# Reordering each pipeline step on the scalar, vector and tensor engines so that scores, row maxima and exponentials come ahead of the transposes and their high and low parts, with the waits of the two output sums split

A Trainium2 kernel in raw Bass, reviewed for correctness before it was run.

## The reference

~~~python
import numpy as np
import jax
import jax.numpy as jnp
def _softmax(x, axis=-1):
    return jax.nn.softmax(x, axis=axis)
def _gelu(x):
    return jax.nn.gelu(x, approximate=True)
def _silu(x):
    return jax.nn.silu(x)
def _sigmoid(x):
    return jax.nn.sigmoid(x)
def _layernorm(x, axis=-1, eps=1e-05):
    m = jnp.mean(x, axis=axis, keepdims=True)
    v = jnp.var(x, axis=axis, keepdims=True)
    return (x - m) / jnp.sqrt(v + eps)
def _scatter_add(tgt, idx, src, axis=0):
    return tgt.at[idx].add(src)
def _segment_sum(src, seg, n):
    return jax.ops.segment_sum(src, seg, n)
kernel_name = 'mk_conv_seq_d1_conv_nchw256_r2_31b3e3'
def setup_inputs(seed: int=0):
    np.random.seed(seed)
    _w = jnp.asarray
    def _rec_inputs():
        import jax
        import jax.numpy as jnp
        _gk = jax.random.key(seed)
        x = 7.22e-05 + 1 * jax.random.normal(jax.random.fold_in(_gk, 1), (8, 128, 32, 32), jnp.float32)
        return x
    x = _rec_inputs()
    def _L0_conv_setup():
        import jax, jax.numpy as jnp
        import numpy as np
        BN_EPS = 1e-05
        key = jax.random.key(seed)
        ks = jax.random.split(key, 8)
        B, C, H, W = (8, 128, 32, 32)
        Ci = 64
        s_in = 1.0 / np.sqrt(C)
        s_int = 1.0 / np.sqrt(Ci)
        return {'x': jax.random.normal(ks[0], (B, C, H, W), jnp.float32), 'w_g': jax.random.normal(ks[1], (Ci, C), jnp.float32) * s_in, 'b_g': jnp.zeros((Ci,), jnp.float32), 'w_theta': jax.random.normal(ks[2], (Ci, C), jnp.float32) * s_in, 'b_theta': jnp.zeros((Ci,), jnp.float32), 'w_phi': jax.random.normal(ks[3], (Ci, C), jnp.float32) * s_in, 'b_phi': jnp.zeros((Ci,), jnp.float32), 'w_out': jax.random.normal(ks[4], (C, Ci), jnp.float32) * s_int, 'b_out': jnp.zeros((C,), jnp.float32), 'bn_gamma': jnp.ones((C,), jnp.float32), 'bn_beta': jnp.zeros((C,), jnp.float32), 'bn_mean': jnp.zeros((C,), jnp.float32), 'bn_var': jnp.ones((C,), jnp.float32)}
    _L0_conv_all = _L0_conv_setup()
    _L0_conv_in = {k: v for k, v in _L0_conv_all.items() if k in ('w_g', 'b_g', 'w_theta', 'b_theta', 'w_phi', 'b_phi', 'w_out', 'b_out', 'bn_gamma', 'bn_beta', 'bn_mean', 'bn_var')}
    del _L0_conv_all
    return {'x': x, 'L0_conv_w_g': _L0_conv_in['w_g'], 'L0_conv_b_g': _L0_conv_in['b_g'], 'L0_conv_w_theta': _L0_conv_in['w_theta'], 'L0_conv_b_theta': _L0_conv_in['b_theta'], 'L0_conv_w_phi': _L0_conv_in['w_phi'], 'L0_conv_b_phi': _L0_conv_in['b_phi'], 'L0_conv_w_out': _L0_conv_in['w_out'], 'L0_conv_b_out': _L0_conv_in['b_out'], 'L0_conv_bn_gamma': _L0_conv_in['bn_gamma'], 'L0_conv_bn_beta': _L0_conv_in['bn_beta'], 'L0_conv_bn_mean': _L0_conv_in['bn_mean'], 'L0_conv_bn_var': _L0_conv_in['bn_var']}
def reference(x, L0_conv_w_g, L0_conv_b_g, L0_conv_w_theta, L0_conv_b_theta, L0_conv_w_phi, L0_conv_b_phi, L0_conv_w_out, L0_conv_b_out, L0_conv_bn_gamma, L0_conv_bn_beta, L0_conv_bn_mean, L0_conv_bn_var):
    import jax
    import jax.numpy as jnp
    def _L0_conv_ref(x, w_g, b_g, w_theta, b_theta, w_phi, b_phi, w_out, b_out, bn_gamma, bn_beta, bn_mean, bn_var):
        import jax, jax.numpy as jnp
        import numpy as np
        BN_EPS = 1e-05
        B, C, H, W = x.shape
        Ci = w_g.shape[0]
        N = H * W
        g = (jnp.einsum('bchw,oc->bhwo', x, w_g) + b_g).reshape(B, N, Ci)
        theta = (jnp.einsum('bchw,oc->bhwo', x, w_theta) + b_theta).reshape(B, N, Ci)
        phi = (jnp.einsum('bchw,oc->bohw', x, w_phi) + b_phi[:, None, None]).reshape(B, Ci, N)
        att = jax.nn.softmax(jnp.einsum('bnc,bcm->bnm', theta, phi), axis=-1)
        y = jnp.einsum('bnm,bmc->bnc', att, g).reshape(B, H, W, Ci)
        out = jnp.einsum('bhwc,oc->bohw', y, w_out) + b_out[:, None, None]
        inv = bn_gamma / jnp.sqrt(bn_var + BN_EPS)
        out = out * inv[:, None, None] + (bn_beta - bn_mean * inv)[:, None, None]
        return x + out
    def _gn(v, G=32, eps=1e-05):
        B_, C_, H_, W_ = v.shape
        g = v.reshape(B_, G, C_ // G, H_, W_)
        m = jnp.mean(g, axis=(2, 3, 4), keepdims=True)
        s = jnp.var(g, axis=(2, 3, 4), keepdims=True)
        return ((g - m) / jnp.sqrt(s + eps)).reshape(v.shape)
    def _ln_c(v, eps=1e-06):
        m = jnp.mean(v, axis=1, keepdims=True)
        s = jnp.var(v, axis=1, keepdims=True)
        return (v - m) / jnp.sqrt(s + eps)
    def _ln_t(v, eps=1e-05):
        m = jnp.mean(v, axis=-1, keepdims=True)
        s = jnp.var(v, axis=-1, keepdims=True)
        return (v - m) / jnp.sqrt(s + eps)
    def _to_tokens(v):
        B_, C_, H_, W_ = v.shape
        return v.reshape(B_, C_, H_ * W_).transpose(0, 2, 1)
    def _from_tokens(t, like):
        B_, C_, H_, W_ = like.shape
        return t.transpose(0, 2, 1).reshape(B_, C_, H_, W_)
    x = _L0_conv_ref(x, L0_conv_w_g, L0_conv_b_g, L0_conv_w_theta, L0_conv_b_theta, L0_conv_w_phi, L0_conv_b_phi, L0_conv_w_out, L0_conv_b_out, L0_conv_bn_gamma, L0_conv_bn_beta, L0_conv_bn_mean, L0_conv_bn_var)
    return x
_drawn_inputs = setup_inputs
def setup_inputs(seed=0):
    import zlib
    import numpy as np
    out = dict(_drawn_inputs(seed))
    spreads = {'L0_conv_b_g': (0.0, 0.1),
     'L0_conv_b_theta': (0.0, 0.1),
     'L0_conv_b_phi': (0.0, 0.1),
     'L0_conv_b_out': (0.0, 0.1),
     'L0_conv_bn_gamma': (1.0, 0.2),
     'L0_conv_bn_beta': (0.0, 0.1),
     'L0_conv_bn_mean': (0.0, 0.1),
     'L0_conv_bn_var': (1.0, 0.2)}
    factors = {}
    for name, (base, spread) in spreads.items():
        noise = np.random.default_rng([zlib.crc32(name.encode()), seed]).standard_normal(out[name].shape)
        drawn = base * np.exp(spread * noise) if base else spread * noise
        out[name] = jnp.asarray(drawn.astype(out[name].dtype))
    for name, factor in factors.items():
        out[name] = (out[name] * factor).astype(out[name].dtype)
    return out
~~~

## The kernel before

This version passed the check below.

Parts that the change does not touch are left out, as marked.

~~~python
def build_nonlocal_attention(nc, x, w_tp_t, w_g_t, w_out_t, channel_vectors, out):
    import math
    from contextlib import ExitStack
    import concourse.bass as bass
    from concourse import mybir
    F32 = mybir.dt.float32
    F32R = mybir.dt.float32r
    F16 = mybir.dt.float16
    ALU = mybir.AluOpType
    ACT = mybir.ActivationFunctionType
    AX = mybir.AxisListType
    B, C, H, W = x.shape
    N = H * W
    CI = w_g_t.shape[1]
    P = 128
    BANK = 512
    EPS = 1e-5
    PROB_SCALE = 2.0 ** 15
    G_TOP = 2.0 ** 14
    G_LEAST = 1e-30
    MT = N // P
    TILES = B * MT
    HALF_TILES = BANK // P
    HALVES = TILES // HALF_TILES
    PER_IMAGE = N // BANK
    STEPS = 2 * MT
    LAG = 4
    STACKS = 6
    PROB_RING = 4
    WARM_UP = 6
    BY_DMA = (1, 5, 7)
    BY_PE = tuple(place for place in range(MT) if place not in BY_DMA)
    IN_HALF = tuple(tuple(place % HALF_TILES for place in BY_DMA if place // HALF_TILES == part)
                    for part in range(PER_IMAGE))
    LOG_SCALE = math.log(PROB_SCALE)
    LAST_HALF = TILES - HALF_TILES
    LAST_PIECES = (slice(0, BANK - P), slice(BANK - P, BANK))
# ... lines 38 to 41 left out
    with ExitStack() as ctx:
        def sbuf(name, shape, dt):
            return ctx.enter_context(nc.sbuf_tensor(name, shape, dt))
        def psum(name, shape, dt=F32):
            return ctx.enter_context(nc.psum_tensor(name, shape, dt))
        def sem(name):
            return ctx.enter_context(nc.semaphore(name))
# ... lines 49 to 58 left out
        BIAS_TP, BIAS_TT, BIAS_PP, B_OUT, GAMMA, BETA, MEAN, VAR = (vec[:, i:i + 1] for i in range(8))
        VAR_EPS, STD, RSTD, INV, MEAN_INV, BETA_SHIFT, BIAS_SUM, SHIFT = (bn[:, i:i + 1] for i in range(8))
# ... lines 61 to 85 left out
        inv_row = [nc.dram_tensor(f"inv_row{i}", (BANK,), F32).ap() for i in range(2)]
# ... lines 87 to 154 left out
        block = ctx.enter_context(nc.Block())
        def tile_at(it, k):
            return it * STEPS + k
        def half_at(it, k):
            return it * (STEPS // HALF_TILES) + k // HALF_TILES
        def image_at(it, k):
            return it * (STEPS // MT) + k // MT
        def exists(index, count):
            return not isinstance(index, int) or 0 <= index < count
        def wait(eng, semaphore, value):
# ... lines 165 to 168 left out
        def in_last_half(t):
            return isinstance(t, int) and t >= LAST_HALF
        def by_dma(it, k):
            return k % MT in BY_DMA and not in_last_half(tile_at(it, k))
        def counted(it, k, places):
            before = sum(place < k % MT for place in places)
            return it * (STEPS // MT * len(places)) + k // MT * len(places) + before
        def flip_at(it, k):
            if in_last_half(tile_at(it, k)):
                return counted(0, LAST_HALF, BY_PE) + tile_at(it, k) - LAST_HALF
# ... lines 179 to 181 left out
        def moved_each(k):
            return 16 * len(IN_HALF[ring_of(k)])
        def moved_by(it, k):
            return it * (STEPS // MT * moved_each(k)) + (k // MT + 1) * moved_each(k)
        def ring_of(k):
            return k // HALF_TILES % 2
        def is_first(image):
            return isinstance(image, int) and image == 0
        def run_steps(eng, step, head=MT):
            turns = (TILES - head - MT) // STEPS
            for k in range(head):
# ... lines 193 to 196 left out
            for k in range(head, TILES - turns * STEPS + LAG):
                step(turns, k)
        @block.sync
        def _(sp):
            def load_x(b, r):
                for c in range(PER_IMAGE):
                    cols = slice(c * BANK, (c + 1) * BANK)
                    src = x_v[:, b, cols] if isinstance(b, int) else x_v[:, bass.ds(b, 1), cols]
                    sp.dma_start(x_in[r][:, cols], src).then_inc(x_arrived[r][c], 16)
# ... lines 206 to 210 left out
            def store(it, k):
                h = half_at(it, k)
                if not exists(h, HALVES):
                    return
                part = (k // HALF_TILES) % PER_IMAGE
                ring = (k // MT) % 2
                sp.wait_ge(result_ready, h + 1)
                cols = slice(part * BANK, (part + 1) * BANK)
                dst = out_v[:, image_at(it, k), cols] if isinstance(h, int) else \
                    out_v[:, bass.ds(image_at(it, k), 1), cols]
                sp.dma_start(dst, resid[ring][:, cols]).then_inc(stored[ring], 16)
            def restack(target, to, source, start, r):
                sp.dma_start(target[to:to + CI, :].bitcast(F32),
                             source[start:start + CI, :].bitcast(F32)).then_inc(stacked[r], 16)
            def turn_hi(t):
                if t < 0 or not by_dma(0, t):
                    return
                ring, slot = ring_of(t), t % HALF_TILES
                wait(sp, y_ready, t // HALF_TILES - 1)
                sp.wait_ge(p_hi_ready, move_at(0, t) + 1)
                sp.dma_start_transpose(pt_hi[ring][:, :, slot * P:(slot + 1) * P],
                                       p_hi[t % MT][:, :]).then_inc(hi_moved[ring], 16)
            def turn_lo(t):
                if t < 0 or not by_dma(0, t):
                    return
                ring, slot = ring_of(t), t % HALF_TILES
                sp.wait_ge(p_lo_ready, move_at(0, t) + 1)
                sp.dma_start_transpose(pt_lo[ring][:, :, slot * P:(slot + 1) * P],
                                       p_lo[t % MT][:, :]).then_inc(lo_moved[ring], 16)
            def inv_to_row(h):
                if not 0 <= h < HALVES - 1:
                    return
                at = h * HALF_TILES % STEPS
# ... lines 244 to 247 left out
            def inv_to_all(h):
                if not 0 <= h < HALVES - 1:
                    return
                sp.wait_ge(inv_in_row, 16 * (h + 1))
# ... lines 252 to 254 left out
            def image(it, k):
                b, r = image_at(it, k), (k // MT) % 2
                store(it, k - 2 * MT + HALF_TILES)
                inv_to_row(2 * b - 1)
                turn_hi(MT * b - 1)
                turn_lo(MT * b - 1)
                if exists(b + 2, B):
                    sp.wait_ge(g_ready, b + 1)
                    sp.wait_ge(resid_ready, b + 1)
                    load_x(b + 2, r)
                inv_to_all(2 * b - 1)
                if exists(b + 1, B):
                    sp.wait_ge(hi_ready, b + 1)
                    restack(theta_hl[1 - r], 0, hi, 0, 1 - r)
# ... lines 269 to 286 left out
            for n, piece in enumerate(LAST_PIECES):
                sp.wait_ge(result_ready, HALVES + n)
                cols = slice(N - BANK + piece.start, N - BANK + piece.stop)
                sp.dma_start(out_v[:, B - 1, cols], resid[1][:, cols]).then_inc(stored[1], 16)
            sp.wait_ge(stored[0], 16 * HALVES // 2)
            sp.wait_ge(stored[1], 16 * (HALVES // 2 + 1))
        @block.gpsimd
        def _(pool):
# ... lines 295 to 299 left out
            def hold(semaphore, value):
                if not isinstance(value, int):
                    pool.reg_mov(level, value)
                    pool.wait_ge(ident_ready, 1)
                    pool.wait_ge(semaphore, level)
                elif value > 0:
                    pool.wait_ge(semaphore, value)
            def step(it, k):
                b, j, r = image_at(it, k), k % MT, k // MT % 2
                if j == 2 and exists(b + 1, B):
                    hold(proj_out, 2 * b + 2)
                    if not is_first(b):
                        hold(stacked[r], it * 16 * STACKS + 16 * STACKS * ((k // MT + 1) // 2))
                    nc.gpsimd.tensor_scalar(out=hi[:, :], in0=qk[:, :], scalar1=1.0, scalar2=0.0,
                                            op0=ALU.mult, op1=ALU.add).then_inc(hi_ready, 1)
                    hold(hi_ready, b + 1)
                    for c in range(PER_IMAGE):
                        cols = slice(c * BANK, (c + 1) * BANK)
                        nc.gpsimd.tensor_tensor(lo[:, cols], qk[:, cols], hi[:, cols].bitcast(F32),
                                                ALU.subtract).then_inc(lo_ready, 1)
                t = tile_at(it, k - 1)
                if in_last_half(t) and t < TILES:
                    p = probs[(k - 1) % PROB_RING]
                    at = (k - 1) % STEPS
                    hold(inv_sum_ready, HALVES - 1 + t - LAST_HALF + 1)
                    nc.gpsimd.tensor_scalar(out=p[:, :], in0=p[:, :], scalar1=inv_sum[:, at:at + 1],
                                            scalar2=1.0, op0=ALU.mult, op1=ALU.mult).then_inc(probs_scaled, 1)
                if exists(t, TILES) and by_dma(it, k - 1):
                    ring = ring_of(k - 1)
                    p, high, low = probs[(k - 1) % PROB_RING], p_hi[(k - 1) % MT], p_lo[(k - 1) % MT]
                    hold(probs_ready, t + 1)
                    hold(hi_moved[ring], moved_by(it, k - 1) - moved_each(k - 1))
                    nc.gpsimd.tensor_scalar(out=high[:, :], in0=p[:, :], scalar1=1.0, scalar2=0.0,
                                            op0=ALU.mult, op1=ALU.add).then_inc(p_hi_ready, 1)
                    hold(p_hi_ready, move_at(it, k - 1) + 1)
                    hold(lo_moved[ring], moved_by(it, k - 1) - moved_each(k - 1))
                    nc.gpsimd.tensor_tensor(low[:, :], p[:, :], high[:, :],
                                            ALU.subtract).then_inc(p_lo_ready, 1)
                if j == 3 and exists(b, B) and not is_first(b):
                    hold(g_factor_ready, b + 1)
                    nc.gpsimd.tensor_scalar(out=g_parts[r][:, :, 0:CI], in0=g_raw[r][:, :, :],
                                            scalar1=g_factor[:, r:r + 1], scalar2=1.0,
                                            op0=ALU.mult, op1=ALU.mult).then_inc(g_hi_ready, 1)
                    nc.gpsimd.tensor_scalar(out=g_scaled[:, :, :], in0=g_raw[r][:, :, :],
                                            scalar1=g_factor[:, r:r + 1], scalar2=1.0,
                                            op0=ALU.mult, op1=ALU.mult).then_inc(g_scaled_ready, 1)
                if j == 3 and exists(b, B) and not is_first(b):
                    hold(g_hi_ready, b + 1)
                    hold(g_scaled_ready, b)
                    nc.gpsimd.tensor_tensor(g_parts[r][:, :, CI:2 * CI], g_scaled[:, :, :],
                                            g_parts[r][:, :, 0:CI], ALU.subtract).then_inc(g_split, 1)
                if j == 5 and exists(b + 2, B):
                    hold(g_ready, b + 2)
                    split_x(it * 16 + 16 * (k // STEPS + 2), r, 0)
                    split_x(b + 2, r, 1)
                if j == 7 and exists(b + 2, B):
                    split_x(b + 2, r, 2)
                if j == 1 and exists(b, B):
                    hold(shift_ready, 1)
                    for c in range(PER_IMAGE):
# ... lines 360 to 363 left out
            def split_x(count, r, part):
# ... lines 365 to 369 left out
                else:
                    cols = slice((part - 1) * BANK, part * BANK)
                    hold(x_hi_ready, count)
                    nc.gpsimd.tensor_tensor(x_lo[:, cols], x_in[r][:, cols], x_hi[:, cols].bitcast(F32),
# ... lines 374 to 383 left out
            split_x(1, 1, 2)
            run_steps(pool, step, head=STEPS)
        @block.scalar
        def _(act):
# ... lines 388 to 407 left out
            def high_parts(it, k):
                t = tile_at(it, k - 2)
                if exists(t, TILES) and not by_dma(it, k - 2):
                    slot, ring = (k - 2) % HALF_TILES, (k - 2) // HALF_TILES % 2
                    if slot == 0:
                        wait(act, y_ready, half_at(it, k - 2) - 1)
                    for c in range(2):
                        act.wait_ge(flipped, 2 * flip_at(it, k - 2) + c + 1)
                        nc.scalar.activation(
                            pt_hi[ring][:, c * HALF_TILES:(c + 1) * HALF_TILES, slot * P:(slot + 1) * P],
                            ps_flip[c][:, :].rearrange("p (a n) -> p a n", n=P),
                            ACT.Copy, scale=PROB_SCALE).then_inc(pt_hi_ready, 1)
            def exponential(it, k):
                t = tile_at(it, k)
                if exists(t, TILES):
                    act.wait_ge(max_ready, t + 1)
                    if by_dma(it, k - PROB_RING):
                        wait(act, p_lo_ready, move_at(it, k - PROB_RING) + 1)
                    else:
                        wait(act, flipped, 2 * flip_at(it, k - PROB_RING) + 2)
                    nc.scalar.activation(probs[k % PROB_RING][:, :], ps_scores[k % 2][:, :], ACT.Exp,
                                         bias=neg_max[:, k % STEPS:k % STEPS + 1],
                                         accum_out=row_sum[:, k % STEPS:k % STEPS + 1]).then_inc(probs_ready, 1)
            def step(it, k):
                image, j = image_at(it, k), k % MT
                if j in (1, 2) and exists(image + 1, B):
                    c = j - 1
                    act.wait_ge(proj_ready, 2 * image + c + 1)
                    wait(act, lo_ready, 2 * image)
                    nc.scalar.activation(qk[:, c * BANK:(c + 1) * BANK], ps_misc[:, :], ACT.Identity,
                                         bias=BIAS_TP).then_inc(proj_out, 1)
                if j == 5 and exists(image + 1, B):
                    act.wait_ge(g_ready, image + 2)
                    evacuate_g(image + 1, ps_misc[:, :], g_raw[(k // MT + 1) % 2][:, :, :].rearrange("p t c -> p (t c)"))
                if j == 0:
                    exponential(it, k)
                high_parts(it, k)
                if j != 0:
                    exponential(it, k)
            run_steps(act, step)
            act.wait_ge(conv_ready, HALVES - 1)
            scale_y(HALVES - 1, 1, ps_y[:, LAST_PIECES[0]], LAST_PIECES[0])
            scale_y(HALVES, 1, ps_scores[0][:, 0:P], LAST_PIECES[1])
        @block.vector
        def _(dve):
            nc.vector.memset(warm[:, :], 0.0).then_inc(warm_ready, 1)
            dve.wait_ge(vectors_in, 16)
            nc.vector.tensor_scalar(out=VAR_EPS, in0=VAR, scalar1=EPS, scalar2=None,
                                    op0=ALU.add).then_inc(bn_step, 1)
            dve.wait_ge(bn_std, 1)
            nc.vector.reciprocal(RSTD, STD).then_inc(bn_step, 1)
            dve.wait_ge(bn_step, 2)
            nc.vector.tensor_tensor(INV, GAMMA, RSTD, ALU.mult).then_inc(bn_step, 1)
            dve.wait_ge(bn_step, 3)
            nc.vector.tensor_tensor(MEAN_INV, MEAN, INV, ALU.mult).then_inc(bn_step, 1)
            dve.wait_ge(bn_step, 4)
            nc.vector.tensor_tensor(BETA_SHIFT, BETA, MEAN_INV, ALU.subtract).then_inc(bn_step, 1)
            for n, (is_phi, cols, projected) in enumerate(first_order):
                high, target, bias, rows = ((theta_hl[0], theta_hl[0], BIAS_TT, slice(CI, P)),
                                            (phi_hh[0], phi_ll[0], BIAS_PP, slice(0, P)))[is_phi]
                dve.wait_ge(first_hi, n + 1)
                nc.vector.scalar_tensor_tensor(out=target[rows, cols], in0=projected[rows, :],
                                               scalar=bias[rows, :], in1=high[rows, cols].bitcast(F32),
                                               op0=ALU.add, op1=ALU.subtract).then_inc(first_lo, 1)
            def peak_of_g(b, r):
                dve.wait_ge(g_out, b + 1)
# ... lines 474 to 480 left out
            def row_maximum(it, k):
                top = neg_max[:, k % STEPS:k % STEPS + 1]
                dve.wait_ge(scores_ready, tile_at(it, k) + 1)
                nc.vector.tensor_reduce(
                    out=top, in_=ps_scores[k % 2][:, :], op=ALU.max, axis=AX.X,
                    negate=True).then_inc(row_max_ready if by_dma(it, k) else max_ready, 1)
                if by_dma(it, k):
                    dve.wait_ge(row_max_ready, move_at(it, k) + 1)
                    nc.vector.tensor_scalar(out=top, in0=top, scalar1=LOG_SCALE, scalar2=None,
# ... lines 490 to 494 left out
            def scale_y(h, half, r, image, spread):
# ... lines 496 to 498 left out
                nc.vector.scalar_tensor_tensor(
                    out=y_norm[:, :].rearrange("c (t p) -> c t p", p=P),
                    in0=ps_y[:, :].rearrange("c (t p) -> c t p", p=P), scalar=y_unit[:, r:r + 1],
                    in1=inv_all[half][:, :].rearrange("c (p t) -> c t p", t=HALF_TILES),
                    op0=ALU.mult, op1=ALU.mult).then_inc(y_scaled, 1)
# ... lines 504 to 509 left out
            def low_parts(it, k):
                t = tile_at(it, k - 2)
                if exists(t, TILES) and not by_dma(it, k - 2):
                    slot, ring = (k - 2) % HALF_TILES, (k - 2) // HALF_TILES % 2
                    for c in range(2):
                        where = (slice(None), slice(c * HALF_TILES, (c + 1) * HALF_TILES),
                                 slice(slot * P, (slot + 1) * P))
                        dve.wait_ge(pt_hi_ready, 2 * flip_at(it, k - 2) + c + 1)
                        nc.vector.scalar_tensor_tensor(
                            out=pt_lo[ring][where], in0=ps_flip[c][:, :].rearrange("p (a n) -> p a n", n=P),
                            scalar=PROB_SCALE, in1=pt_hi[ring][where],
                            op0=ALU.mult, op1=ALU.subtract).then_inc(pt_lo_ready, 1)
            def next_maximum(it, k):
                if exists(tile_at(it, k + 1), TILES):
                    row_maximum(it, k + 1)
            def step(it, k):
                image, j = image_at(it, k), k % MT
                if j == 0 and exists(image, B) and not is_first(image):
                    read_peak(image, k // MT % 2, ps_misc)
                t = tile_at(it, k - 1)
                if exists(t, TILES) and ((k - 1) % HALF_TILES == HALF_TILES - 1 or in_last_half(t)):
                    at = (k - 1) % STEPS
                    cols = slice(at, at + 1) if in_last_half(t) else slice(at + 1 - HALF_TILES, at + 1)
                    dve.wait_ge(probs_ready, t + 1)
                    if in_last_half(t):
                        nc.vector.reciprocal(inv_sum[:, cols], row_sum[:, cols]).then_inc(inv_sum_ready, 1)
                    else:
                        nc.vector.reciprocal(inv_sum[:, cols], row_sum[:, cols]).then_inc(inv_raw_ready, 1)
                        dve.wait_ge(inv_raw_ready, half_at(it, k - 1) + 1)
                        slots = IN_HALF[ring_of(k - 1)]
                        moved = inv_sum[:, cols.start + slots[0]:cols.start + slots[-1] + 1:2]
                        nc.vector.tensor_scalar(out=moved, in0=moved, scalar1=PROB_SCALE, scalar2=None,
                                                op0=ALU.mult).then_inc(inv_sum_ready, 1)
                h = half_at(it, k - 10)
                if j % HALF_TILES == 2 and exists(h, HALVES - 2):
                    scale_y(h, (k - 10) // HALF_TILES % 2, (k - 10) // MT % 2, image_at(it, k - 10),
                            it * (8 * STEPS // HALF_TILES) + 16 * ((k - 10) // MT + 1))
                if tile_is(it, k, TILES + 1):
                    scale_y(HALVES - 2, 0, 1, B - 1, 8 * HALVES)
                h = half_at(it, k - 11)
                if j % HALF_TILES == 3 and exists(h, HALVES - 2):
                    ring, part = (k - 11) // MT % 2, (k - 11) // HALF_TILES % PER_IMAGE
                    dve.wait_ge(resid_ready, image_at(it, k - 11) + 1)
                    add_residual(h, resid[ring][:, part * BANK:(part + 1) * BANK], ps_misc[:, :])
                if tile_is(it, k, 1):
                    peak_of_g(0, 0)
                if j == 6 and exists(image + 1, B):
                    peak_of_g(image + 1, (k // MT + 1) % 2)
                if j == (2 if is_first(image) else 0) and exists(image, B):
                    r = k // MT % 2
                    if is_first(image):
                        read_peak(image, r, ps_y)
                    dve.wait_ge(g_peak_read, image + 1)
                    nc.vector.tensor_scalar(out=g_unit[:, r:r + 1], in0=g_peak_all[:, r:r + 1],
                                            scalar1=G_LEAST, scalar2=1.0 / G_TOP,
                                            op0=ALU.max, op1=ALU.mult).then_inc(g_unit_ready, 1)
                    dve.wait_ge(g_unit_ready, image + 1)
                    nc.vector.reciprocal(g_factor[:, r:r + 1], g_unit[:, r:r + 1]).then_inc(g_factor_ready, 1)
                    nc.vector.tensor_scalar(out=y_unit[:, r:r + 1], in0=g_unit[:, r:r + 1],
                                            scalar1=1.0 / PROB_SCALE, scalar2=None,
                                            op0=ALU.mult).then_inc(y_unit_ready, 1)
                if tile_is(it, k, 2):
                    dve.wait_ge(g_factor_ready, 1)
                    nc.vector.tensor_scalar(out=g_parts[0][:, :, 0:CI], in0=g_raw[r][:, :, :],
                                            scalar1=g_factor[:, 0:1], scalar2=None,
                                            op0=ALU.mult).then_inc(g_hi_ready, 1)
                if tile_is(it, k, 3):
                    dve.wait_ge(g_hi_ready, 1)
                    nc.vector.scalar_tensor_tensor(out=g_parts[0][:, :, CI:2 * CI], in0=g_raw[0][:, :, :],
                                                   scalar=g_factor[:, 0:1], in1=g_parts[0][:, :, 0:CI],
                                                   op0=ALU.mult, op1=ALU.subtract).then_inc(g_split, 1)
                if j == 0:
                    next_maximum(it, k)
                low_parts(it, k)
                if j != 0:
                    next_maximum(it, k)
            run_steps(dve, step)
            dve.wait_ge(resid_ready, B)
            add_residual(HALVES - 2, resid[1][:, 0:BANK], ps_misc[:, :])
            add_residual(HALVES - 1, resid[1][:, BANK:N - P], ps_scores[1][:, 0:BANK - P])
            add_residual(HALVES, resid[1][:, N - P:N], ps_scores[0][:, BANK:BANK + P])
        @block.tensor
        def _(pe):
            def project_g(target, r, tiles):
                for m in tiles:
                    last = nc.tensor.matmul(target[:, m * CI:(m + 1) * CI], x_in[r][:, m * P:(m + 1) * P],
                                            wg[:, :], start=True, stop=True)
                return last
            def scores(t, it, k):
                r, cols = k // MT % 2, slice(k % MT * P, (k % MT + 1) * P)
                if k % MT == 0 and not (isinstance(t, int) and t == 0):
                    pe.wait_ge(stacked[r], it * 16 * STACKS + 16 * STACKS * ((k // MT + 1) // 2))
                if isinstance(t, int) and t < 2:
                    pe.wait_ge(first_lo, (NEEDED_BY_TILE_0, len(first_order))[t])
                wait(pe, probs_ready, t - 1)
                for n, phi in enumerate((phi_hh[r], phi_ll[r])):
                    for c in range(PER_IMAGE):
                        cc = slice(c * BANK, (c + 1) * BANK)
                        last = nc.tensor.matmul(ps_scores[k % 2][:, cc], theta_hl[r][:, cols], phi[:, cc],
                                                start=(n == 0), stop=(n == 1))
                last.then_inc(scores_ready, 1)
            def spread_peak(b, r, target):
                pe.wait_ge(g_peak_ready, b + 1)
                nc.tensor.transpose(target, g_peak[:, r:r + 1].to_broadcast([P, P]),
                                    ident[:, :]).then_inc(g_peak_spread, 1)
            def sum_high(ring, r, target, to, cols):
                for m in range(MT):
                    nc.tensor.matmul(target[:, to], g_parts[r][:, m, :], pt_hi[ring][:, m, cols],
                                     start=(m == 0), stop=False, skip_group_check=True)
            def sum_low(ring, r, target, to, cols):
                for m in range(MT):
                    side = m % 2
                    last = nc.tensor.matmul(target[side * CI:(side + 1) * CI, to], g_parts[r][:, m, 0:CI],
                                            pt_lo[ring][:, m, cols], start=False, stop=(m >= MT - 2),
                                            skip_group_check=True)
                last.then_inc(y_ready, 1)
            def convolve(h, target, cols):
                pe.wait_ge(y_scaled, h + 1)
                nc.tensor.matmul(target, wout[:, 0:C], y_norm[:, cols],
                                 start=True, stop=True).then_inc(conv_ready, 1)
            pe.wait_ge(warm_ready, 1)
            for _ in range(WARM_UP):
                nc.tensor.matmul(ps_y[:, 0:P], warm[:, :], warm[:, :], start=True, stop=True)
            pe.wait_ge(w_tp_in, 16)
            for is_phi, cols, projected in first_order:
                pe.wait_ge(x_arrived[0][cols.start // BANK], 16)
                nc.tensor.matmul(projected, w_tp[:, 2 * CI * is_phi:2 * CI * (is_phi + 1)],
                                 x_in[0][:, cols], start=True, stop=True).then_inc(first_proj, 1)
            pe.wait_ge(w_g_in, 16)
            project_g(ps_flip[0], 0, range(MT // 2))
            scores(0, 0, 0)
            project_g(ps_flip[0], 0, range(MT // 2, MT)).then_inc(g_ready, 1)
            pe.wait_ge(w_out_in, 32)
            nc.tensor.matmul(ps_flip[1][:, 0:1], wout[0:CI, 0:C], wout[0:CI, C:C + 1],
                             start=True, stop=True).then_inc(g_bias_ready, 1)
            pe.wait_ge(ident_ready, 1)
            def step(it, k):
                image, j = image_at(it, k), k % MT
                t = tile_at(it, k - 2)
                if exists(t, TILES) and not by_dma(it, k - 2):
                    f = flip_at(it, k - 2)
                    if in_last_half(t):
                        pe.wait_ge(probs_scaled, t - LAST_HALF + 1)
                    else:
                        pe.wait_ge(probs_ready, t + 1)
                    for c in range(2):
                        if isinstance(f, int) and f == 0:
                            pe.wait_ge(*((g_out, 1), (shift_ready, 1))[c])
                        wait(pe, pt_lo_ready, 2 * f + c - 1)
                        for a in range(HALF_TILES):
                            m = c * HALF_TILES + a
                            last = nc.tensor.transpose(ps_flip[c][:, a * P:(a + 1) * P],
                                                       probs[(k - 2) % PROB_RING][:, m * P:(m + 1) * P],
                                                       ident[:, :])
                        last.then_inc(flipped, 1)
                h, quarter = half_at(it, k - 6), (k - 6) % HALF_TILES
                ring, r = ring_of(k - 6), (k - 6) // MT % 2
                if quarter == 1 and exists(h, HALVES - 2):
                    pe.wait_ge(pt_lo_ready, 2 * flip_at(it, k - 7 + HALF_TILES))
                    pe.wait_ge(hi_moved[ring], moved_by(it, k - 6))
                    pe.wait_ge(g_split, image_at(it, k - 6) + 1)
                    wait(pe, y_scaled, h)
                    sum_high(ring, r, ps_y, slice(0, BANK), slice(0, BANK))
                t = tile_at(it, k + 1)
                if exists(t, TILES):
                    scores(t, it, k + 1)
                if quarter == 3 and exists(h, HALVES - 2):
                    pe.wait_ge(lo_moved[ring], moved_by(it, k - 6))
                    sum_low(ring, r, ps_y, slice(0, BANK), slice(0, BANK))
                more = exists(image + 1, B)
                if j in (0, 1) and more:
                    if j == 0:
                        if isinstance(image, int) and image == 0:
                            pe.wait_ge(w_lo_ready, 1)
                        pe.wait_ge(x_lo_ready, 2 * image + 1)
                        if not is_first(image):
                            pe.wait_ge(g_peak_read, image + 1)
                    else:
                        pe.wait_ge(x_lo_ready, 2 * image + 2)
                        pe.wait_ge(proj_out, 2 * image + 1)
                    cols = slice(j * BANK, (j + 1) * BANK)
                    for n, (w, xs) in enumerate(((w_tp_hi, x_hi), (w_tp_lo, x_hi), (w_tp_hi, x_lo))):
                        last = nc.tensor.matmul(ps_misc[:, :], w[:, :], xs[:, cols],
                                                start=(n == 0), stop=(n == 2))
                    last.then_inc(proj_ready, 1)
                h = half_at(it, k - 10)
                if j % HALF_TILES == 2 and exists(h, HALVES - 2):
                    if more:
                        pe.wait_ge(*((proj_out, 2 * image + 2) if j == 2 else (g_out, image + 2)))
                    else:
                        wait(pe, result_ready, h)
                    convolve(h, ps_misc[:, :], slice(0, BANK))
                if j == 4 and more:
                    pe.wait_ge(proj_out, 2 * image + 2)
                    wait(pe, result_ready, 2 * image - 1)
                    project_g(ps_misc, (k // MT + 1) % 2, range(MT)).then_inc(g_ready, 1)
                if tile_is(it, k, 1):
                    spread_peak(0, 0, ps_y[:, 0:P])
                if j == 7 and more:
                    wait(pe, result_ready, 2 * image)
                    spread_peak(image + 1, (k // MT + 1) % 2, ps_misc[:, 0:P])
                if tile_is(it, k, TILES - 1):
                    pe.wait_ge(pt_lo_ready, 2 * flip_at(0, LAST_HALF))
                    pe.wait_ge(hi_moved[0], moved_by(0, LAST_HALF - HALF_TILES))
                    pe.wait_ge(g_split, B)
                    pe.wait_ge(y_scaled, HALVES - 2)
                    sum_high(0, 1, ps_y, slice(0, BANK), slice(0, BANK))
                if tile_is(it, k, TILES):
                    pe.wait_ge(lo_moved[0], moved_by(0, LAST_HALF - HALF_TILES))
                    sum_low(0, 1, ps_y, slice(0, BANK), slice(0, BANK))
            run_steps(pe, step)
            pe.wait_ge(result_ready, HALVES - 2)
            convolve(HALVES - 2, ps_misc[:, :], slice(0, BANK))
            pe.wait_ge(pt_lo_ready, 2 * flip_at(0, TILES - 1))
            sum_high(1, 1, ps_y, LAST_PIECES[0], LAST_PIECES[0])
            sum_low(1, 1, ps_y, LAST_PIECES[0], LAST_PIECES[0])
            pe.wait_ge(pt_lo_ready, 2 * flip_at(0, TILES - 1) + 2)
            pe.wait_ge(probs_ready, TILES)
            sum_high(1, 1, ps_scores[0], slice(0, P), LAST_PIECES[1])
            sum_low(1, 1, ps_scores[0], slice(0, P), LAST_PIECES[1])
            convolve(HALVES - 1, ps_scores[1][:, 0:BANK - P], LAST_PIECES[0])
            convolve(HALVES, ps_scores[0][:, BANK:BANK + P], LAST_PIECES[1])
def kernel(x, L0_conv_w_g, L0_conv_b_g, L0_conv_w_theta, L0_conv_b_theta, L0_conv_w_phi, L0_conv_b_phi,
           L0_conv_w_out, L0_conv_b_out, L0_conv_bn_gamma, L0_conv_bn_beta, L0_conv_bn_mean, L0_conv_bn_var):
# ... lines 734 to 751 left out
    args = [nc.dram_tensor(name, a.shape, mybir.dt.from_np(a.dtype), kind="ExternalInput").ap()
            for name, a in arrays.items()]
    shape = arrays["x_in_dram"].shape
    out = nc.dram_tensor("out_dram", shape, mybir.dt.float32, kind="ExternalOutput").ap()
# ... lines 756 to 758 left out
~~~

## The change

The change shortens the chain from scores through row maximum to exponential by issuing that chain ahead of the transposes and the high and low parts in every step. ScalarE runs `exponential` before `high_parts`, VectorE runs `next_maximum` before `low_parts`, and TensorE issues `scores(k + 1)` and the small `ps_misc` matmuls before it transposes tile k-2. `sum_high` now waits only for the high parts it reads, and `sum_low` takes the wait on the low parts. `sum_low` follows the transposes in steps where the tile k-2 goes through TensorE.

~~~diff
--- before.py
+++ after.py
@@ -438,13 +438,10 @@
                                          bias=BIAS_TP).then_inc(proj_out, 1)
                 if j == 5 and exists(image + 1, B):
                     act.wait_ge(g_ready, image + 2)
                     evacuate_g(image + 1, ps_misc[:, :], g_raw[(k // MT + 1) % 2][:, :, :].rearrange("p t c -> p (t c)"))
-                if j == 0:
-                    exponential(it, k)
+                exponential(it, k)
                 high_parts(it, k)
-                if j != 0:
-                    exponential(it, k)
             run_steps(act, step)
             act.wait_ge(conv_ready, HALVES - 1)
             scale_y(HALVES - 1, 1, ps_y[:, LAST_PIECES[0]], LAST_PIECES[0])
             scale_y(HALVES, 1, ps_scores[0][:, 0:P], LAST_PIECES[1])
@@ -577,13 +574,10 @@
                     dve.wait_ge(g_hi_ready, 1)
                     nc.vector.scalar_tensor_tensor(out=g_parts[0][:, :, CI:2 * CI], in0=g_raw[0][:, :, :],
                                                    scalar=g_factor[:, 0:1], in1=g_parts[0][:, :, 0:CI],
                                                    op0=ALU.mult, op1=ALU.subtract).then_inc(g_split, 1)
-                if j == 0:
-                    next_maximum(it, k)
+                next_maximum(it, k)
                 low_parts(it, k)
-                if j != 0:
-                    next_maximum(it, k)
             run_steps(dve, step)
             dve.wait_ge(resid_ready, B)
             add_residual(HALVES - 2, resid[1][:, 0:BANK], ps_misc[:, :])
             add_residual(HALVES - 1, resid[1][:, BANK:N - P], ps_scores[1][:, 0:BANK - P])
@@ -642,13 +636,12 @@
             pe.wait_ge(w_out_in, 32)
             nc.tensor.matmul(ps_flip[1][:, 0:1], wout[0:CI, 0:C], wout[0:CI, C:C + 1],
                              start=True, stop=True).then_inc(g_bias_ready, 1)
             pe.wait_ge(ident_ready, 1)
-            def step(it, k):
-                image, j = image_at(it, k), k % MT
-                t = tile_at(it, k - 2)
-                if exists(t, TILES) and not by_dma(it, k - 2):
-                    f = flip_at(it, k - 2)
+            def transposes(it, k):
+                t = tile_at(it, k)
+                if exists(t, TILES) and not by_dma(it, k):
+                    f = flip_at(it, k)
                     if in_last_half(t):
                         pe.wait_ge(probs_scaled, t - LAST_HALF + 1)
                     else:
                         pe.wait_ge(probs_ready, t + 1)
@@ -658,23 +651,26 @@
                         wait(pe, pt_lo_ready, 2 * f + c - 1)
                         for a in range(HALF_TILES):
                             m = c * HALF_TILES + a
                             last = nc.tensor.transpose(ps_flip[c][:, a * P:(a + 1) * P],
-                                                       probs[(k - 2) % PROB_RING][:, m * P:(m + 1) * P],
+                                                       probs[(k) % PROB_RING][:, m * P:(m + 1) * P],
                                                        ident[:, :])
                         last.then_inc(flipped, 1)
+            def step(it, k):
+                image, j = image_at(it, k), k % MT
                 h, quarter = half_at(it, k - 6), (k - 6) % HALF_TILES
                 ring, r = ring_of(k - 6), (k - 6) // MT % 2
                 if quarter == 1 and exists(h, HALVES - 2):
-                    pe.wait_ge(pt_lo_ready, 2 * flip_at(it, k - 7 + HALF_TILES))
+                    pe.wait_ge(pt_hi_ready, 2 * flip_at(it, k - 7 + HALF_TILES))
                     pe.wait_ge(hi_moved[ring], moved_by(it, k - 6))
                     pe.wait_ge(g_split, image_at(it, k - 6) + 1)
                     wait(pe, y_scaled, h)
                     sum_high(ring, r, ps_y, slice(0, BANK), slice(0, BANK))
                 t = tile_at(it, k + 1)
                 if exists(t, TILES):
                     scores(t, it, k + 1)
-                if quarter == 3 and exists(h, HALVES - 2):
+                if quarter == 3 and by_dma(it, k - 2) and exists(h, HALVES - 2):
+                    pe.wait_ge(pt_lo_ready, 2 * flip_at(it, k - 9 + HALF_TILES))
                     pe.wait_ge(lo_moved[ring], moved_by(it, k - 6))
                     sum_low(ring, r, ps_y, slice(0, BANK), slice(0, BANK))
                 more = exists(image + 1, B)
                 if j in (0, 1) and more:
@@ -702,8 +698,14 @@
                 if j == 4 and more:
                     pe.wait_ge(proj_out, 2 * image + 2)
                     wait(pe, result_ready, 2 * image - 1)
                     project_g(ps_misc, (k // MT + 1) % 2, range(MT)).then_inc(g_ready, 1)
+                transposes(it, k - 2)
+                h = half_at(it, k - 6)
+                if quarter == 3 and not by_dma(it, k - 2) and exists(h, HALVES - 2):
+                    pe.wait_ge(pt_lo_ready, 2 * flip_at(it, k - 9 + HALF_TILES))
+                    pe.wait_ge(lo_moved[ring], moved_by(it, k - 6))
+                    sum_low(ring, r, ps_y, slice(0, BANK), slice(0, BANK))
                 if tile_is(it, k, 1):
                     spread_peak(0, 0, ps_y[:, 0:P])
                 if j == 7 and more:
                     wait(pe, result_ready, 2 * image)
~~~

## The check

The check is the build for the chip, then a run in the instruction-level simulator with its race detector on. The run must end, and the outputs must be finite and agree with the reference within bounds. The ways it can end:

A. it passes
B. a data race: two accesses to the same memory (SBUF, PSUM or DRAM) that nothing orders, a PSUM bank conflict among them
C. a semaphore race: a wait that different increments can meet, or an increment or clear that is not ordered with a wait and can change what the wait sees
D. deadlock or hang: instructions wait on each other for ever, whether the build finds the cycle, the simulator stops, or the run times out
E. NaN or inf turns up in an output or on the way
F. wrong values: finite, but they differ from the reference by more than the check allows
G. a read of memory that was never written or still holds another tile's data, or an access out of bounds
H. the build refuses the kernel: no space, an operand or instruction that the hardware rules do not allow, or a check of the builder such as low-precision accumulation
I. the chip stops the program with an error

## The review, before the run

Constants: 64 tiles, 8 per image, 4 per half. Places 0, 2, 3, 4 and 6 are transposed on TensorE and places 1, 5 and 7 by DMA. Tiles 60 to 63 all go through TensorE.

**Deadlock from the new order (greatest risk).** In TensorE step k the work now ahead of `transposes(it, k - 2)` must not depend on those transposes.
- `scores(k+1)` waits for `probs_ready >= k`, which is exp(k-1) in ScalarE step k-1. Everything ScalarE does before it needs at most `flipped` of tile k-4 (TensorE step k-2) or tile k-5 (step k-3).
- `sum_high` at k = 4h+7 needs high parts up to tile k-4, and `y_scaled >= h` from VectorE step 4h+6. VectorE reaches that after `low_parts(4h+3)`, fed by TensorE step 4h+5.
- Projection at j=0 waits for `g_peak_read`, at the top of VectorE step j=0. At j=1 it waits for `proj_out`, at the top of ScalarE step j=1. ScalarE gets there after the high parts of place 6, transposed in TensorE step j=0.
- `convolve` at j=2 and j=6 waits for `proj_out` or `g_out`, plus `y_scaled`. All are produced before `high_parts` or `low_parts` of the same step.
- `project_g` at j=4 needs result 2·image-1, from VectorE step j=3. `spread_peak` at j=7 needs result 2·image, from the top of VectorE step j=7. Neither needs a later transpose.
- `transposes(k-2)` waits for `pt_lo_ready` of the previous flip, tile k-3 or earlier. That is VectorE step k-1, which needs only TensorE step k-1.
- VectorE `next_maximum` before `low_parts` needs `scores(k+1)`, now earlier in TensorE step k. ScalarE `exponential(k)` needs the maximum from VectorE step k-1.

No cycle is found.

**Wait values.** `sum_high` uses `2 * flip_at(it, k - 7 + HALF_TILES)`. At k=7 this is flip_at(4)=3, so 6, covering tiles 0, 2 and 3. At k=11 it is flip_at(8)=5, so 10. `sum_low` uses k-5: at k=9 it is 6, and at k=13 it is 10. In the loop it adds 10 flips per trip, and k=17 and k=21 give 8 and 10 flips plus 10·it, as they should. The last guarded half is 13, at k=59 and k=61; flip_at(56) stays outside the last-half branch.

**Exactly one `sum_low` per half.** The guards `by_dma(it, k - 2)` and `not by_dma(it, k - 2)` are complementary. k%8=1 gives place 7, the early site; k%8=5 gives place 3, the late site. `h` is recomputed before the late site because the convolve code overwrote it. `quarter`, `ring` and `r` are untouched, since `transposes` has its own scope. `y_ready` therefore still counts one per guarded half.

**pt_hi and pt_lo reuse.** Dropping the low wait at `sum_high` would matter if `y_ready` no longer implied that VectorE had finished reading `pt_hi`. `sum_low` now waits for `pt_lo_ready` before it increments `y_ready`, so ScalarE's `wait(act, y_ready, ...)` and SP's `turn_hi` still follow those reads. In the slots that `low_parts` writes, `pt_lo` is rewritten only after `pt_hi_ready` of a later half, which inherits that order. The DMA slots keep `hi_moved` and `lo_moved`.

**PSUM.** `ps_flip[c]` is rewritten after `2 * f + c - 1` low parts, and those follow ScalarE's read. `ps_scores` is rewritten after exp, which follows the maximum. `ps_y` is restarted after `y_scaled`, and no other writer of that bank falls between `sum_high` and `sum_low`. The order of `ps_misc` users is unchanged.

**probs ring.** `exponential(k)` still waits for `flipped` or `p_lo_ready` of tile k-4. `transposes` indexes `probs[(k) % PROB_RING]` with the shifted argument, so it is the same buffer as before.

**Start and tail.** Negative tiles fail `exists`. Flip 0 keeps its `g_out` and `shift_ready` waits. Tiles 60 to 63 keep `probs_scaled`, and the steps for tiles 63 and 64 keep their order after the transposes.

**Numerics, shapes.** The operands and the accumulation order within each sum are unchanged.

The least trusted place is the late `sum_low` at k%8=5. VectorE step k+1, ScalarE's slot-0 wait and SP's `turn_hi` of place 5 all hang on it, but none of them feeds TensorE step k.

Chances: A 89%, B 3%, C 1%, D 4%, E 0.5%, F 1%, G 0.5%, H 0.5%, I 0.5%.

Forecast: A.

## The result

The version passed the check. It also gave the right result on a Trainium2 chip.

## An earlier try

An earlier version of this change failed with a data race:

~~~text
PsumBankConflict: PSUM bank conflict (core 0): PE WRITE(ps_y) and the earlier DVE READ(ps_y) both use PSUM bank 6, partitions 0-31, and nothing orders them: the earlier instruction is DVE instruction #286 and engine PE is only synchronized with DVE instructions through #285. Two engines may not access one 2048-byte PSUM bank within the same 32-partition quadrant at the same time, reads included and whether or not their bytes overlap (here partitions 0-127 on DVE and 0-63 on PE): the bank is one single-ported RAM per partition and the hardware does not arbitrate. On trn2 the NEFF runs to completion and NRT reports TRAINIUM_NC_ERROR_TYPE_PSUM_COLLISION (NRT_EXEC_COMPLETED_WITH_ERR, code 1004), a colliding read can return corrupted data and a colliding Activation or DVE write is mostly dropped; measured for every pairing of a PE write, an Activation read or write and a DVE read or write in one block, clean across quadrants and across banks. Order the two with a semaphore wait, or put them on different banks. (neuron-cc's scheduler fences such pairs, in a pass concourse does not run; Tile serializes the accesses to each PSUM bank.)
[cut]
~~~

From that version to this one:

~~~diff
--- before.py
+++ after.py
@@ -694,18 +694,19 @@
                         pe.wait_ge(*((proj_out, 2 * image + 2) if j == 2 else (g_out, image + 2)))
                     else:
                         wait(pe, result_ready, h)
                     convolve(h, ps_misc[:, :], slice(0, BANK))
                 if j == 4 and more:
                     pe.wait_ge(proj_out, 2 * image + 2)
                     wait(pe, result_ready, 2 * image - 1)
                     project_g(ps_misc, (k // MT + 1) % 2, range(MT)).then_inc(g_ready, 1)
                 transposes(it, k - 2)
+                h = half_at(it, k - 6)
                 if quarter == 3 and not by_dma(it, k - 2) and exists(h, HALVES - 2):
                     pe.wait_ge(pt_lo_ready, 2 * flip_at(it, k - 9 + HALF_TILES))
                     pe.wait_ge(lo_moved[ring], moved_by(it, k - 6))
                     sum_low(ring, r, ps_y, slice(0, BANK), slice(0, BANK))
                 if tile_is(it, k, 1):
                     spread_peak(0, 0, ps_y[:, 0:P])
                 if j == 7 and more:
                     wait(pe, result_ready, 2 * image)
                     spread_peak(image + 1, (k // MT + 1) % 2, ps_misc[:, 0:P])
~~~

## Which parts matter

Each of these was run through the same check:

- the change without its part at lines 442 to 446 (from `if j == 0:`) of the kernel before: passed the check
- the change without its part at lines 668 to 668 (from `pe.wait_ge(pt_lo_ready, 2 * flip_at(it, k - 7 + HALF_TILES))`) of the kernel before: passed the check
- the change without its part at lines 676 to 706 (from `if quarter == 3 and exists(h, HALVES - 2):`) of the kernel before: deadlocked ("DeadlockException: Deadlock detected! / simulate(): machine quiescent with 56 timeline(s) still parked — deadlock: /   core 0 I-1247: parked on SemWait { wait: SyncWait { sync_type: semaphore, id: 145, ant_name: Some("pt_hi_ready"), wait_mode: sem_ge_imm, wait_value: Some(1), wait_reg: None }, receive_overhead_ns: 7 }")

## Why

The version passed. Three kinds of place could have broken it.

**One low sum per half, and the index behind it.** The low sum now stands at two sites, guarded by `by_dma(it, k - 2)` and `not by_dma(it, k - 2)`. The convolve code between them sets `h = half_at(it, k - 10)`. The late site therefore needs its own `h = half_at(it, k - 6)`, and the earlier try lacked that line.

With the stale value, counting shows one trip that differs. Take tile 65, which is it=3, k=17. There `(k - 6) % HALF_TILES` is 3. Tile k-2 is tile 63, in the last half, so `by_dma` is false and the late site is reached.
- Fresh h is half_at(3, 11) = 14, and `exists(14, HALVES - 2)` is false.
- Stale h is half_at(3, 7) = 13, and it exists.

The earlier try thus issued an extra `sum_low` into `ps_y` after the one for half 14 at tile 64. In its step for tile 65 VectorE reads `ps_y` in `scale_y(HALVES - 2, 0, 1, B - 1, 8 * HALVES)`. Before the extra write TensorE has waited for `y_scaled` only up to `HALVES - 2`, which does not cover half 14.

The tool text fits: PE WRITE(ps_y) on partitions 0-63, which is side 0 of `sum_low`, against a DVE READ(ps_y) on 0-127. The text names no trip, so the trip is derived from the code. The one-line difference between the two versions decides the cause.

**Split waits.** `sum_high` now waits on `pt_hi_ready`, and `sum_low` waits on `pt_lo_ready` up to `flip_at(it, k - 9 + HALF_TILES)`. At k=9 that is flip_at(4) = 3, a count of 6, covering tiles 0, 2 and 3. At k=13 it is 10.

VectorE reads `pt_hi` while it makes `pt_lo`. Because `sum_low` waits for those low parts before it increments `y_ready`, ScalarE's `wait(act, y_ready, ...)` still protects `pt_hi` from an early rewrite. The run that kept the old low wait at `sum_high` also passed, so the weaker wait is not needed for correctness. A version that leaves out only the new wait in `sum_low` was not run. By the code the loop's low sums would still follow VectorE's writes of the low parts, because `wait(pe, pt_lo_ready, 2 * f + c - 1)` in `transposes` has reached the needed count by then: 6 in step 6 for the sum at k=9, and 14 in step 13, ahead of the sum there that needs 10.

**Work moved ahead of the transposes.** TensorE now waits for `proj_out`, `g_peak_read` and `result_ready` before it calls `transposes(it, k - 2)`. This holds because the producers come before `high_parts` and `low_parts` in their own steps.

A slip here would be to move the ScalarE `Identity` evacuation below `high_parts`. At k=10, TensorE's convolve wait on `proj_out` precedes the transposes of tile 8. ScalarE would wait on `flipped` for tile 8 before it made that `proj_out`, which closes a cycle. This was not run.

The ScalarE reorder is not required either: the run without it passed.

**The deadlocked run.** Leaving out lines 676 to 706 removes the only call of `transposes`, since the earlier hunk had already turned the inline code into a function. No transpose then increments `flipped`. In ScalarE's step 2, `high_parts` waits for `flipped` 1 before it can increment `pt_hi_ready`. In VectorE's step 2, `low_parts` waits for `pt_hi_ready` 1, which is the value in the message. That run shows that the call is needed. It says nothing about the order of the steps.

The evidence does not settle whether the VectorE reorder is needed, since no run left it out. Nor does it show whether anything became faster, since no timing is shown.

## On a chip

This version also gave the right result on a Trainium2 chip, as the result shows. A simulator pass alone leaves open how real timing overlaps the engines. The Trainium skill's page "PSUM — Partial Sum Buffer" says that the hardware neither arbitrates nor stalls when two engines meet in one bank and quadrant, so safety there rests on the waits in the code.

## The review in hindsight

The forecast was right. The step that decided it is "`h` is recomputed before the late site because the convolve code overwrote it": that is the one line by which this version differs from the try that raced. The review also distrusted the right site, the late `sum_low`.

One statement is too broad: "k%8=1 gives place 7, the early site." At tile 65, k%8 is 1, but tile 63 lies in the last half. `by_dma` is then false and control reaches the late site. Only `exists(14, HALVES - 2)` stops it there, and with the stale `h` it would not have. The review looked at k%8=5, where the stale and fresh values let the same trips through, and did not work out this tail trip. The conclusion was unharmed, because the fresh `h` closes the guard.

## What to carry to other kernels

When a guarded block moves further down a step, check each name in its guard for a new assignment in between, and evaluate the guard on the tail trips, where it should turn false. There a stale index may add one extra write instead of dropping one, and in the earlier try the result was a PSUM bank conflict. When one wait is split in two, check that the semaphore which frees the buffer still follows every reader. When a run with a part left out fails, first see whether the part held the only call of something.
